# Residual add of the second layer moved from the output projection's PSUM accumulation to Pool and VectorE, with the evacuation and store semaphores recounted

A Trainium2 kernel in raw Bass, reviewed for correctness before it was run.

## The reference

~~~python
import numpy as np
import jax
import jax.numpy as jnp
def _softmax(x, axis=-1):
    return jax.nn.softmax(x, axis=axis)
def _gelu(x):
    return jax.nn.gelu(x, approximate=True)
def _silu(x):
    return jax.nn.silu(x)
def _sigmoid(x):
    return jax.nn.sigmoid(x)
def _layernorm(x, axis=-1, eps=1e-05):
    m = jnp.mean(x, axis=axis, keepdims=True)
    v = jnp.var(x, axis=axis, keepdims=True)
    return (x - m) / jnp.sqrt(v + eps)
def _scatter_add(tgt, idx, src, axis=0):
    return tgt.at[idx].add(src)
def _segment_sum(src, seg, n):
    return jax.ops.segment_sum(src, seg, n)
kernel_name = 'mk_seq_preln_d1_jaxref_r8_8495e8'
def setup_inputs(seed: int=0):
    np.random.seed(seed)
    _w = jnp.asarray
    def _L0_attn_setup():
        import jax, jax.numpy as jnp
        import numpy as np
        DIM = 256
        DT_RANK = 64
        DIM_INNER = 256
        D_STATE = 32
        B_SZ = 4
        L = 256
        def _selective_scan(u, delta, A, Bm, Cm, D_param):
            def step(h, inp):
                delta_t, B_t, C_t, u_t = inp
                dA = jnp.exp(delta_t[:, :, None] * A[None])
                dBu = (delta_t * u_t)[:, :, None] * B_t[:, None, :]
                h = dA * h + dBu
                y_t = jnp.einsum('bdn,bn->bd', h, C_t)
                return (h, y_t)
            b = u.shape[0]
            h0 = jnp.zeros((b, A.shape[0], A.shape[1]), dtype=u.dtype)
            xs = (jnp.moveaxis(delta, 1, 0), jnp.moveaxis(Bm, 1, 0), jnp.moveaxis(Cm, 1, 0), jnp.moveaxis(u, 1, 0))
            _, ys = jax.lax.scan(step, h0, xs)
            y = jnp.moveaxis(ys, 0, 1)
            return y + u * D_param[None, None, :]
        key = jax.random.key(seed)
        ks = jax.random.split(key, 6)
        x = jax.random.normal(ks[0], (B_SZ, L, DIM), dtype=jnp.float32)
        z = jax.random.normal(ks[1], (B_SZ, L, DIM_INNER), dtype=jnp.float32)
        W_bc = jax.random.normal(ks[2], (DT_RANK + 2 * D_STATE, DIM), dtype=jnp.float32) * DIM ** (-0.5)
        W_dt = jax.random.normal(ks[3], (DIM_INNER, DT_RANK), dtype=jnp.float32) * DT_RANK ** (-0.5)
        b_dt = jax.random.normal(ks[4], (DIM_INNER,), dtype=jnp.float32) * 0.1
        A_log = jnp.log(jnp.tile(jnp.arange(1, D_STATE + 1, dtype=jnp.float32), (DIM_INNER, 1)))
        D_param = jnp.ones((DIM_INNER,), dtype=jnp.float32)
        return {'x': x, 'z': z, 'W_bc': W_bc, 'W_dt': W_dt, 'b_dt': b_dt, 'A_log': A_log, 'D_param': D_param}
    _L0_attn_in = _L0_attn_setup()
    def _L0_ffn_setup():
        import jax, jax.numpy as jnp
        import numpy as np
        L, B, D = (256, 1, 256)
        H = 16
        DK, DV = (D // 2, D)
        HDK, HDV = (DK // H, DV // H)
        RATIO = 2
        BASE = 10000.0
        EPS = 1e-05
        def _apply_rotary(x, cos, sin):
            d2 = x.shape[-1] // 2
            x1, x2 = (x[..., :d2], x[..., d2:])
            return jnp.concatenate([x1 * cos - x2 * sin, x2 * cos + x1 * sin], axis=-1)
        key = jax.random.key(seed)
        ks = jax.random.split(key, 8)
        s = 0.02
        return {'x': jax.random.normal(ks[0], (L, B, D), jnp.float32), 'conv_w': jax.random.normal(ks[1], (D, 2), jnp.float32) * 0.5, 'Wq': jax.random.normal(ks[2], (D, DK), jnp.float32) * s, 'Wk': jax.random.normal(ks[3], (D, DK), jnp.float32) * s, 'Wv': jax.random.normal(ks[4], (D, DV), jnp.float32) * s, 'Wg': jax.random.normal(ks[5], (D, DV), jnp.float32) * s, 'router_w': jax.random.normal(ks[6], (H, HDV, RATIO), jnp.float32) * s, 'Wout': jax.random.normal(ks[7], (DV, D), jnp.float32) * s}
    _L0_ffn_in = _L0_ffn_setup()
    _d = {'L0_attn_x': _L0_attn_in['x'], 'L0_attn_z': _L0_attn_in['z'], 'L0_attn_W_bc': _L0_attn_in['W_bc'], 'L0_attn_W_dt': _L0_attn_in['W_dt'], 'L0_attn_b_dt': _L0_attn_in['b_dt'], 'L0_attn_A_log': _L0_attn_in['A_log'], 'L0_attn_D_param': _L0_attn_in['D_param'], 'L0_ffn_conv_w': _L0_ffn_in['conv_w'], 'L0_ffn_Wq': _L0_ffn_in['Wq'], 'L0_ffn_Wk': _L0_ffn_in['Wk'], 'L0_ffn_Wv': _L0_ffn_in['Wv'], 'L0_ffn_Wg': _L0_ffn_in['Wg'], 'L0_ffn_router_w': _L0_ffn_in['router_w'], 'L0_ffn_Wout': _L0_ffn_in['Wout']}
    _x0 = _d['L0_attn_x']
    _d['L0_attn_x'] = jax.random.normal(jax.random.fold_in(jax.random.key(seed), 1), (4, 1024, 256), dtype=_x0.dtype)
    del _x0
    return _d
def reference(L0_attn_x, L0_attn_z, L0_attn_W_bc, L0_attn_W_dt, L0_attn_b_dt, L0_attn_A_log, L0_attn_D_param, L0_ffn_conv_w, L0_ffn_Wq, L0_ffn_Wk, L0_ffn_Wv, L0_ffn_Wg, L0_ffn_router_w, L0_ffn_Wout):
    def _L0_attn_ref(x, z, W_bc, W_dt, b_dt, A_log, D_param):
        import jax, jax.numpy as jnp
        import numpy as np
        DIM = 256
        DT_RANK = 64
        DIM_INNER = 256
        D_STATE = 32
        B_SZ = 4
        L = 256
        def _selective_scan(u, delta, A, Bm, Cm, D_param):
            def step(h, inp):
                delta_t, B_t, C_t, u_t = inp
                dA = jnp.exp(delta_t[:, :, None] * A[None])
                dBu = (delta_t * u_t)[:, :, None] * B_t[:, None, :]
                h = dA * h + dBu
                y_t = jnp.einsum('bdn,bn->bd', h, C_t)
                return (h, y_t)
            b = u.shape[0]
            h0 = jnp.zeros((b, A.shape[0], A.shape[1]), dtype=u.dtype)
            xs = (jnp.moveaxis(delta, 1, 0), jnp.moveaxis(Bm, 1, 0), jnp.moveaxis(Cm, 1, 0), jnp.moveaxis(u, 1, 0))
            _, ys = jax.lax.scan(step, h0, xs)
            y = jnp.moveaxis(ys, 0, 1)
            return y + u * D_param[None, None, :]
        A = -jnp.exp(A_log)
        deltaBC = jnp.einsum('bld,od->blo', x, W_bc)
        dt_r = deltaBC[..., :DT_RANK]
        Bm = deltaBC[..., DT_RANK:DT_RANK + D_STATE]
        Cm = deltaBC[..., DT_RANK + D_STATE:]
        dt = jnp.einsum('blr,dr->bld', dt_r, W_dt)
        delta = jax.nn.softplus(dt + b_dt[None, None, :])
        y = _selective_scan(x, delta, A, Bm, Cm, D_param)
        return y
    def _L0_ffn_ref(x, conv_w, Wq, Wk, Wv, Wg, router_w, Wout):
        import jax, jax.numpy as jnp
        import numpy as np
        L, B, D = (256, 1, 256)
        H = 16
        DK, DV = (D // 2, D)
        HDK, HDV = (DK // H, DV // H)
        RATIO = 2
        BASE = 10000.0
        EPS = 1e-05
        def _apply_rotary(x, cos, sin):
            d2 = x.shape[-1] // 2
            x1, x2 = (x[..., :d2], x[..., d2:])
            return jnp.concatenate([x1 * cos - x2 * sin, x2 * cos + x1 * sin], axis=-1)
        x = jnp.transpose(x, (1, 0, 2))
        b, l, d = x.shape
        x_prev = jnp.pad(x, ((0, 0), (1, 0), (0, 0)))[:, :l]
        x = jax.nn.silu(x_prev * conv_w[:, 0] + x * conv_w[:, 1])
        q = jax.nn.silu(x @ Wq)
        k = x @ Wk
        v = x @ Wv
        g = x @ Wg
        q = q.reshape(b, l, H, HDK).transpose(0, 2, 1, 3)
        k = k.reshape(b, l, H, HDK).transpose(0, 2, 1, 3)
        v = v.reshape(b, l, H, HDV).transpose(0, 2, 1, 3)
        inv_freq = 1.0 / BASE ** (jnp.arange(0, HDK, 2, dtype=jnp.float32) / HDK)
        freqs = jnp.arange(l, dtype=jnp.float32)[:, None] * inv_freq[None, :]
        cos, sin = (jnp.cos(freqs), jnp.sin(freqs))
        q = _apply_rotary(q, cos, sin)
        k = _apply_rotary(k, cos, sin)
        logits = jnp.einsum('bhld,hdr->bhlr', v, router_w)
        scores = jax.nn.softmax(logits, axis=-1)
        onehot = jax.nn.one_hot(jnp.argmax(scores, axis=-1), RATIO, dtype=scores.dtype)
        masked_scores = scores * onehot
        masked_ind = onehot
        sum_ind = jnp.cumsum(masked_ind, axis=2)
        norm = jnp.where(sum_ind > 0, 1.0 / jnp.maximum(sum_ind, 1.0), 0.0)[..., None]
        q_exp = q[:, :, :, None, :] * masked_scores[..., None] * norm
        k_exp = k[:, :, :, None, :] * masked_ind[..., None]
        q_exp = q_exp.reshape(b, H, l, RATIO * HDK)
        k_exp = k_exp.reshape(b, H, l, RATIO * HDK)
        qk = jnp.einsum('bhld,bhmd->bhlm', q_exp, k_exp) * HDK ** (-0.5)
        mask = jnp.tril(jnp.ones((l, l), dtype=qk.dtype))
        qk = qk * mask
        o = jnp.einsum('bhlm,bhmd->bhld', qk, v)
        o = o.transpose(0, 2, 1, 3)
        mu = jnp.mean(o, axis=-1, keepdims=True)
        var = jnp.var(o, axis=-1, keepdims=True)
        o = (o - mu) / jnp.sqrt(var + EPS)
        out = jax.nn.silu(g) * o.reshape(b, l, d)
        out = out @ Wout
        return jnp.transpose(out, (1, 0, 2))
    x = L0_attn_x
    x = x + _L0_attn_ref(_layernorm(x, axis=-1), L0_attn_z, L0_attn_W_bc, L0_attn_W_dt, L0_attn_b_dt, L0_attn_A_log, L0_attn_D_param)
    x = x + _L0_ffn_ref(_layernorm(x, axis=-1), L0_ffn_conv_w, L0_ffn_Wq, L0_ffn_Wk, L0_ffn_Wv, L0_ffn_Wg, L0_ffn_router_w, L0_ffn_Wout)
    return x
_drawn_inputs = setup_inputs
def setup_inputs(seed=0):
    import zlib
    import numpy as np
    out = dict(_drawn_inputs(seed))
    spreads = {'L0_attn_D_param': (1.0, 0.2)}
    factors = {'L0_ffn_conv_w': 8.0,
     'L0_ffn_Wq': 8.0,
     'L0_ffn_Wk': 8.0,
     'L0_ffn_Wv': 8.0,
     'L0_ffn_Wg': 8.0,
     'L0_ffn_router_w': 8.0,
     'L0_ffn_Wout': 8.0}
    for name, (base, spread) in spreads.items():
        noise = np.random.default_rng([zlib.crc32(name.encode()), seed]).standard_normal(out[name].shape)
        drawn = base * np.exp(spread * noise) if base else spread * noise
        out[name] = jnp.asarray(drawn.astype(out[name].dtype))
    for name, factor in factors.items():
        out[name] = (out[name] * factor).astype(out[name].dtype)
    return out
~~~

## The kernel before

This version passed the check below.

Parts that the change does not touch are left out, as marked.

~~~python
import math
from contextlib import ExitStack
import concourse.bass as bass
from concourse import mybir
F32 = mybir.dt.float32
BF16 = mybir.dt.bfloat16
ALU = mybir.AluOpType
ACT = mybir.ActivationFunctionType
AX = mybir.AxisListType
B, L, D, N, R = 4, 1024, 256, 32, 64
P = 128
EPS = 1e-5
LT = L // P
TC = 32
TS = 16
CHUNKS = L // TC
SUBS = TC // TS
GROUPS = 4
GD = D // GROUPS
DQ, DG = 4, D // 4
UNIT_DG = 4
UNITS = DG // UNIT_DG
STEPS = SUBS * GROUPS
UNITS_PER_STEP = UNITS // STEPS
TERMS = 6
PARTS = 3
MOVING_PART = (0, 0, 0, 1, 1, 2)
COPIES = ((0, 3), (3, 2), (5, 1))
STATION_PART = (0, 1, 2, 0, 1, 0)
ROWS = DQ * TERMS * B
QROWS = TERMS * B
DU_COLS = TC // 4 * D
BANK = 512
H, HK, HV = 16, 8, 16
DK = H * HK
TURNS = 4
COL_V, COL_K = 0, D
COL_DIFF = COL_K + TURNS * DK
COL_Q = COL_DIFF + H
COL_G = COL_Q + DK
WCOLS = COL_G + D
ROPE_BASE = 10000.0
# ... lines 43 to 47 left out
def build(nc, x, W_bc, W_dt, b_dt, A_log, D_param, conv_w, Wq, Wk, Wv, Wg, router_w, Wout, out):
    ctx = ExitStack()
    with ctx:
        def sb(name, shape, dt=F32):
            return ctx.enter_context(nc.sbuf_tensor(name, shape, dt))
        def sem(name):
            return ctx.enter_context(nc.semaphore(name))
        def scratch(name, shape, dt):
            return nc.dram_tensor(name, shape, dt).ap()
# ... lines 57 to 62 left out
        SLOT = 1024
        NSLOT = 24
# ... lines 65 to 67 left out
        CHUNK_ELEMS = D * TC
# ... lines 69 to 77 left out
        y_rows = [sb(f"y_rows{k}", [P, D]) for k in range(2)]
        ident = sb("ident", [P, P])
        pacer = sb("pacer", [P, 1])
        zeros = sb("zeros", [P, GD])
        own_batch = sb("own_batch", [P, B])
        psum = ctx.enter_context(nc.psum_tensor("psum", [P, 8 * BANK], F32))
        def bank(i, n=1):
            return psum[:, i * BANK:(i + n) * BANK]
        names = """own_made b_filled a_sta_zeroed c_sta_zeroed carried wv_sum wv_mean
            wv_centred weights_loaded ident_zeroed ident_ready zeros_ready wT_psum wT_ready a_exp a_neg a_hi
            a_res a_mid a_stored a_sta_loaded ones_ready stats_done var_done veps_ready rstd_ready xn_ready
            xnT_psum xnT_ready dT_psum dT_ready dtr_psum bc_psum dtr_ready c_ready dt_psum sp_abs sp_exp sp_ln delta_ready
            du_ready dhi_ready dres_ready dmid_ready dlo_ready uhi_ready ures_ready umid_ready ulo_ready
            bhi_ready bres_ready bmid_ready blo_ready xd_ready base_ready half_ready args_ready exp_done
            b_ready carry_ready decay_reset scan_done contract_done cpad_ready y_evac fw_loaded
            rd_ready wvT_psum wvT_ready wvd_psum wvd_ready tables_ready f_turned f_turn
            f_x1 f_stats f_aggr f_veps f_rstd f_shift
            f_xn f_xnT f_tap f_conv f_xcT f_proj_v f_proj_q f_proj_k0 f_proj_k1 f_proj_k23 f_proj_g f_q f_g f_df f_th
            f_qk_prod f_qkd f_ind f_eq f_cnt f_rcp f_sm f_wt f_cf f_av f_av_sum f_sq f_sumsq f_wt2 f_gvar f_seed
            f_square f_slope f_newton f_root f_factor f_gscaled f_gated f_gT_psum f_gT f_outp f_evac""".split()
        S = {n: sem(n) for n in names}
        x_loaded = [sem(f"x_loaded{k}") for k in range(2)]
        b_stored = [sem(f"b_stored{k}") for k in range(2)]
        base_stored = [sem(f"base_stored{k}") for k in range(2)]
        delta_stored = [sem(f"delta_stored{k}") for k in range(2)]
        du_stored = [sem(f"du_stored{k}") for k in range(2)]
        md_loaded = [sem(f"md_loaded{k}") for k in range(2)]
        mu_loaded = [sem(f"mu_loaded{k}") for k in range(2)]
        y_stored = [sem(f"y_stored{k}") for k in range(2)]
        f_loaded = [sem(f"f_loaded{k}") for k in range(2)]
        out_stored = [sem(f"out_stored{k}") for k in range(2)]
        x_t = [slot(0), slot(1)]
        xn = [slot(2), slot(3)]
        xnT = [slot(4), slot(5)]
        dtr = [slot(6)[:, 0:512], slot(6)[:, 512:1024]]
# ... lines 113 to 139 left out
        FY = 6
# ... lines 141 to 149 left out
        AV_TMP = (None, 13 * SLOT, 12 * SLOT + 512, 12 * SLOT + 256)
# ... lines 151 to 156 left out
        def before(lt, k):
            return (lt - k) // 2
        def piped(eng, start, step, peeled=1, tail=2):
            start()
            for lt in range(2 * peeled):
# ... lines 162 to 165 left out
            for lt in range(LT - tail, LT):
                step(lt, lt % 2, 2 * peeled, LT - 1 - lt)
        def settle(eng):
            eng.wait_ge(S["weights_loaded"], 16 * 5)
        fw_t = delta_mov[0][:, :].bitcast(F32)
        fs_t = delta_mov[1][:, :].bitcast(F32)
        LH = B * H
        PAIR_OFF = (0, 4 * H, 7 * H, 9 * H)
        PAIRS_LH = 10 * H
        O_OUT = 2 * WCOLS
        O_WVT, O_CONV = O_OUT + 2 * D, O_OUT + 4 * D
        O_ROUTE, O_ROUTE_DIFF, O_RD = O_CONV + 4, O_CONV + 8, O_CONV + 12
        O_COS, O_SIN, O_HALF = O_RD + 32, O_RD + 48, O_RD + 64
# ... lines 179 to 188 left out
        O_IND, O_WT, O_EQ, O_CF, O_SUM, O_FACTOR, O_TURN = 192, 320, 448, 608, 768, 896, 2048
# ... lines 190 to 213 left out
        SCALE = HK ** -0.5
        NEWTON = 3
        FLOADS = 7
        def m_done(eng):
            for k in range(2):
                eng.wait_ge(y_stored[k], 16 * 4 * (CHUNKS // 2))
        def dims(t, off, *d):
            return sub(t, 0, P, off, *d)
        def load_f_weights(eng):
            ld = lambda dst, src: eng.dma_start(dst, src).then_inc(S["fw_loaded"], 16)
            wv = w_all.rearrange("p (h n) -> p h n", h=2)
            for w, o, n in ((Wq, COL_Q, DK), (Wk, COL_K + 3 * DK, DK), (Wv, COL_V, D), (Wg, COL_G, D)):
                ld(wv[:, :, o:o + n], w.rearrange("(h p) n -> p h n", p=P))
            ld(w_out.rearrange("p (h n) -> p h n", h=2), Wout.rearrange("(h p) n -> p h n", p=P))
            ld(conv.rearrange("p (h n) -> p h n", h=2), conv_w.rearrange("(h p) n -> p h n", p=P))
            ld(rt.rearrange("p (h n) -> p h n", h=2),
               dram(router_w, 0, (2, P), (2 * P, 2), (1, 2)))
        def f_load(eng, lt, k):
            for tile, source in ((fraw[k], y_d), (fbase[k], base_d)):
                eng.dma_start(tile.rearrange("p (b d) -> p b d", b=B),
                              dram(source, lt * (P * D), (D, P), (L * D, B), (1, D))).then_inc(f_loaded[k], 16)
        def phase_f_sync(eng):
            def load(lt):
                eng.wait_ge(S["f_x1"], lt - 1)
                f_load(eng, lt, lt % 2)
            load(2)
            m_done(eng)
            for lt in range(3, LT):
                load(lt)
            for lt in range(LT):
                eng.wait_ge(S["f_evac"], 2 * lt + 2)
                eng.dma_start(dram(out, lt * (P * D), (D, P), (L * D, B), (1, D)),
                              fout[lt % 2].rearrange("p (b d) -> p b d", b=B)).then_inc(out_stored[lt % 2], 16)
            for k in range(2):
                eng.wait_ge(out_stored[k], 16 * (LT // 2))
        def rope_table(pool, turn):
            for i in range(HK // 2):
                f = turn / ROPE_BASE ** (2 * i / HK)
                o = turn * (HK // 2) + i
                pool.memset(cos_t[:, o:o + 1], math.cos(f))
                ins = pool.memset(sin_t[:, o:o + 1], math.sin(f))
            ins.then_inc(S["tables_ready"], 1)
        def constants(pool):
            pool.memset(fhalf, -0.5)
            pool.memset(feq[:, PAIR_OFF[3]:PAIRS_LH], 1.0)
            pool.memset(fcnt[:, 3 * H:4 * H], 1.0).then_inc(S["tables_ready"], 1)
# ... lines 260 to 273 left out
        def turned_keys(pool, turn):
            hk = HK // 2
            keys = dims(fw_t, COL_K + 3 * DK, (WCOLS, 2), (hk, 2 * H), (1, hk))
            half = lambda t, j: t.rearrange("p (a h j i) -> p a h j i", a=2, j=2, i=hk)[:, :, :, j, :]
            mine = lambda j: dims(fw_t, COL_K + (3 - turn) * DK + j * hk, (WCOLS, 2), (HK, H), (1, hk))
            if turn == 1:
                pool.wait_ge(S["fw_loaded"], 16 * FLOADS)
                pool.wait_ge(S["tables_ready"], B + 1)
            for dst, table in ((turn_c, O_COS), (turn_s, O_SIN)):
                pool.tensor_tensor(dst.rearrange("p (a h i) -> p a h i", a=2, i=hk), keys,
                                   dims(fw_t, table + turn * hk, (0, 2), (0, 2 * H), (1, hk)), ALU.mult)\
                    .then_inc(S["f_turn"], 1)
            pool.wait_ge(S["f_turn"], 2 * turn)
            pool.tensor_tensor(mine(0), half(turn_c, 0), half(turn_s, 1), ALU.add)
            pool.tensor_tensor(mine(1), half(turn_c, 1), half(turn_s, 0), ALU.subtract).then_inc(S["f_turned"], 1)
        def phase_f_pool(pool):
            def x1(lt):
                pool.wait_ge(f_loaded[lt % 2], 32 * (lt // 2 + 1))
                if lt >= FY:
                    pool.wait_ge(S["f_outp"], lt - FY + 1)
                pool.tensor_tensor(fy[lt % FY], fraw[lt % 2], fbase[lt % 2], ALU.add).then_inc(S["f_x1"], 1)
            def rstds(lt):
                pool.wait_ge(S["f_veps"], lt + 1)
                if lt >= 2:
                    pool.wait_ge(S["f_xn"], lt - 1)
                pool.tensor_tensor(frstd[lt % 2], fveps, fhalf, ALU.pow).then_inc(S["f_rstd"], 1)
            def gates(lt):
                pool.wait_ge(S["f_factor"], lt + 1)
                pool.wait_ge(S["f_g"], 2 * lt + 2)
                g = fg[lt % 2].rearrange("p (c e) -> p c e", e=HV)
                pool.tensor_tensor(g, g, dims(fs_t, O_FACTOR, (1, LH), (0, HV)), ALU.mult).then_inc(S["f_gscaled"], 1)
            def values(lt):
                o = fo[lt % 2]
                for m in range(1, B):
                    pool.wait_ge(S["f_av"], B * lt + m + 1)
                    if m > 1:
                        pool.wait_ge(S["f_av_sum"], 3 * lt + m - 1)
                    n = (B - m) * D
                    pool.tensor_tensor(o[:, 0:n], o[:, 0:n], arena[:, AV_TMP[m]:AV_TMP[m] + n], ALU.add)\
                        .then_inc(S["f_av_sum"], 1)
            x1(0)
            x1(1)
            for i in range(-2, LT + 1):
                if i + 2 < LT:
                    rstds(i + 2)
                if 2 <= i + 3 < LT:
                    x1(i + 3)
                if 0 <= i - 1 < LT:
                    gates(i - 1)
                if 0 <= i < LT:
                    values(i)
        def routing_columns(pe):
            pe.wait_ge(S["fw_loaded"], 16 * FLOADS)
            pe.wait_ge(S["exp_done"], CHUNKS * UNITS)
            for a in range(2):
                for h in range(2):
                    tr = nc.tensor.transpose(bank(4)[:, (a * 2 + h) * P:(a * 2 + h + 1) * P],
                                             w_all[:, h * WCOLS + COL_V + a * P:h * WCOLS + COL_V + (a + 1) * P],
                                             ident[:, :])
            tr.then_inc(S["wvT_psum"], 1)
            pe.wait_ge(S["wvT_ready"], 1)
            pe.wait_ge(S["rd_ready"], 4)
            for h in range(2):
                for a in range(2):
                    mm = nc.tensor.matmul(bank(5)[:, h * H:(h + 1) * H], wvT[:, (a * 2 + h) * P:(a * 2 + h + 1) * P],
                                          rd[:, a * H:(a + 1) * H], start=(a == 0), stop=(a == 1))
            mm.then_inc(S["wvd_psum"], 1)
        K1_DF, K0_DF = 3 * DK, 3 * DK + H
        K3_DF, K2_AT = DK, DK + H
        def phase_f_pe(pe):
            def transposes(lt):
# ... lines 345 to 348 left out
                for h in range(2):
                    for b in range(B):
                        o = (h * B + b) * P
                        tr = nc.tensor.transpose(psum[:, o:o + P], fxn[:, b * D + h * P:b * D + (h + 1) * P],
                                                 ident[:, :])
                    tr.then_inc(S["f_xnT"], 1)
            def project(lt, b, at, col, n):
                for h in range(2):
                    xc = fxcT[lt % 2][:, (h * B + b) * P:(h * B + b + 1) * P]
                    mm = nc.tensor.matmul(psum[:, at:at + n], xc, w_all[:, h * WCOLS + col:h * WCOLS + col + n],
                                          start=(h == 0), stop=(h == 1))
                return mm
# ... lines 361 to 389 left out
            def gates_23(lt):
                pe.wait_ge(S["f_qk_prod"], B * lt + 4)
                pe.wait_ge(S["f_df"], 2 * lt + 2)
                for b in (2, 3):
                    mm = project(lt, b, 5 * BANK + (3 - b) * D, COL_G, D)
                mm.then_inc(S["f_proj_g"], 1)
            def values(lt):
                if lt:
                    pe.wait_ge(S["f_av"], B * lt)
                for b in range(B):
                    mm = project(lt, b, 2 * BANK + b * D, COL_V, D)
                mm.then_inc(S["f_proj_v"], 1)
            def gate_transposes(lt):
                pe.wait_ge(S["f_gated"], lt + 1)
                if lt:
                    pe.wait_ge(S["f_evac"], 2 * lt)
                else:
                    pe.wait_ge(S["y_evac"], CHUNKS)
                for h in range(2):
                    for p in range(B):
                        o = 6 * BANK + (h * B + B - 1 - p) * P
                        tr = nc.tensor.transpose(psum[:, o:o + P], fgt[:, p * D + h * P:p * D + (h + 1) * P],
                                                 ident[:, :])
                    tr.then_inc(S["f_gT_psum"], 1)
            def output(lt):
                pe.wait_ge(S["f_gT"], 2 * lt + 2)
                for half in range(2):
                    nc.tensor.matmul(bank(6 + half), ident[:, :], fy[lt % FY][:, half * BANK:(half + 1) * BANK],
                                     start=True, stop=False, skip_group_check=True)
                for b in range(B):
                    for h in range(2):
                        mm = nc.tensor.matmul(psum[:, 6 * BANK + b * D:6 * BANK + (b + 1) * D],
                                              fgT[:, (h * B + b) * P:(h * B + b + 1) * P],
                                              w_out[:, h * D:(h + 1) * D], start=False, stop=(h == 1),
                                              skip_group_check=True)
                mm.then_inc(S["f_outp"], 1)
            for i in range(-1, LT + 2):
                main, ahead, done = 0 <= i < LT, i + 1 < LT, 0 <= i - 2
                if done:
                    gate_transposes(i - 2)
                if main:
                    keys_23(i)
                if ahead:
                    transposes(i + 1)
                if main:
                    gates_01(i)
                    gates_23(i)
                if done:
                    output(i - 2)
                if ahead:
# ... lines 440 to 443 left out
        def copy_routing_columns(act):
            act.wait_ge(S["wvT_psum"], 1)
            nc.scalar.copy(wvT, bank(4)).then_inc(S["wvT_ready"], 1)
            act.wait_ge(S["wvd_psum"], 1)
            nc.scalar.copy(dims(fw_t, COL_DIFF, (WCOLS, 2), (1, H)),
                           bank(5)[:, 0:2 * H].rearrange("p (a h) -> p a h", a=2)).then_inc(S["wvd_ready"], 1)
        def phase_f_act(act):
            def normalise(lt):
# ... lines 452 to 454 left out
                for b in range(B):
                    ins = nc.scalar.activation(fxn[:, b * D:(b + 1) * D], fy[lt % FY][:, b * D:(b + 1) * D],
                                               ACT.Identity, bias=fshift[lt % 2][:, b:b + 1],
                                               scale=frstd[lt % 2][:, b:b + 1])
# ... lines 459 to 469 left out
            def query_silu(lt):
                act.wait_ge(S["f_proj_q"], lt + 1)
                if lt:
                    act.wait_ge(S["f_qk_prod"], B * lt)
                nc.scalar.activation(fq, bank(4), ACT.Silu).then_inc(S["f_q"], 1)
            def routing(lt):
                act.wait_ge(S["f_proj_k1"], lt + 1)
# ... lines 477 to 479 left out
                act.wait_ge(S["f_qk_prod"], B * lt + 2)
                nc.scalar.copy(fdf[:, 2 * H:4 * H], bank(4)[:, K1_DF:K1_DF + 2 * H]).then_inc(S["f_df"], 1)
                act.wait_ge(S["f_proj_k23"], lt + 1)
                nc.scalar.copy(fdf[:, 0:2 * H].rearrange("p (a h) -> p a h", a=2),
                               dims(psum, 5 * BANK + K3_DF, (K2_AT + 2 * DK - K3_DF, 2), (1, H)))\
                    .then_inc(S["f_df"], 1)
# ... lines 486 to 488 left out
                nc.scalar.activation(fabs, fabs, ACT.Tanh).then_inc(S["f_th"], 1)
            def gate_silu(lt, half):
                act.wait_ge(S["f_proj_g"], 2 * lt + half + 1)
                if lt >= 2 and half == 0:
                    act.wait_ge(S["f_gated"], lt - 1)
                nc.scalar.activation(fg[lt % 2][:, (1 - half) * BANK:(2 - half) * BANK], bank(4 + half), ACT.Silu)\
                    .then_inc(S["f_g"], 1)
            def squares(lt):
                act.wait_ge(S["f_av_sum"], 3 * lt + 3)
                if lt:
                    act.wait_ge(S["f_sumsq"], lt)
                nc.scalar.activation(fsq, fo[lt % 2], ACT.Square).then_inc(S["f_sq"], 1)
            def gT_copies(lt):
                for h in range(2):
                    act.wait_ge(S["f_gT_psum"], 2 * lt + h + 1)
                    if lt and h == 0:
                        act.wait_ge(S["f_outp"], lt)
                    nc.scalar.copy(fgT[:, h * BANK:(h + 1) * BANK], bank(6 + h)).then_inc(S["f_gT"], 1)
            def evacuate(lt):
                act.wait_ge(S["f_outp"], lt + 1)
                if lt >= 2:
                    act.wait_ge(out_stored[lt % 2], 16 * (lt // 2))
                for half in range(2):
                    nc.scalar.copy(fout[lt % 2][:, half * BANK:(half + 1) * BANK], bank(6 + half))\
                        .then_inc(S["f_evac"], 1)
            for i in range(-1, LT + 2):
                main, ahead, done = 0 <= i < LT, i + 1 < LT, 0 <= i - 2
                if ahead:
                    normalise(i + 1)
                if done:
                    gT_copies(i - 2)
                if main:
                    routing(i)
                if ahead:
                    taps(i + 1)
                if main:
                    gate_silu(i, 0)
                    gate_silu(i, 1)
                if ahead:
                    conv_silu(i + 1)
                if done:
                    evacuate(i - 2)
                if ahead:
                    query_silu(i + 1)
                if main:
                    squares(i)
        def phase_f_dve(dve):
            V = nc.vector
            def centre_v_columns():
                dve.wait_ge(S["fw_loaded"], 16 * FLOADS)
                dve.wait_ge(S["wvT_psum"], 1)
                wv_heads = dims(fw_t, COL_V, (WCOLS, 2), (HV, H), (1, HV))
                head_means = dims(fs_t, O_SUM, (H, 2), (1, H), (0, HV))
                V.tensor_reduce(fsum[0][:, 0:2 * H].rearrange("p (a h) -> p a h", a=2), wv_heads, AX.X, ALU.add)\
                    .then_inc(S["wv_sum"], 1)
                dve.wait_ge(S["wv_sum"], 1)
# ... lines 545 to 548 left out
            def statistics(lt):
                dve.wait_ge(S["f_x1"], lt + 1)
                for b in range(B):
                    ins = V.bn_stats(fstats[:, 6 * b:6 * b + 6], fy[lt % FY][:, b * D:(b + 1) * D])
                ins.then_inc(S["f_stats"], 1)
                dve.wait_ge(S["f_stats"], lt + 1)
# ... lines 555 to 558 left out
                dve.wait_ge(S["f_aggr"], lt + 1)
                V.tensor_scalar(fveps, fmv[:, 1:8:2], EPS, None, ALU.add).then_inc(S["f_veps"], 1)
            def shift(lt):
                dve.wait_ge(S["f_rstd"], lt + 1)
                V.scalar_tensor_tensor(out=fshift[lt % 2], in0=fmv[:, 0:7:2], scalar=-1.0, in1=frstd[lt % 2],
                                       op0=ALU.mult, op1=ALU.mult).then_inc(S["f_shift"], 1)
            def conv_tap(lt, h):
                dve.wait_ge(S["f_tap"], 2 * lt + h + 1)
                later = fxc[:, h * BANK + P:(h + 1) * BANK]
                V.scalar_tensor_tensor(out=later, in0=bank(h)[:, 0:3 * P], scalar=conv[:, 2 * h:2 * h + 1],
                                       in1=later, op0=ALU.mult, op1=ALU.add).then_inc(S["f_conv"], 1)
            K_AT = (5 * BANK, 4 * BANK, 5 * BANK + K2_AT, 5 * BANK)
            def qk_product(lt, m):
# ... lines 572 to 600 left out
            def best_score(lt):
                dve.wait_ge(S["f_th"], 2 * lt + 2)
                V.tensor_scalar(fsm, fabs, 0.5 * SCALE, 0.5 * SCALE, ALU.mult, ALU.add).then_inc(S["f_sm"], 1)
            def one_over_count(lt):
                dve.wait_ge(S["f_cnt"], 3 * lt + 3)
# ... lines 606 to 638 left out
            def variance_eps(lt):
                dve.wait_ge(S["f_gvar"], 2 * lt + 1)
                V.tensor_scalar(fgv, fgv, EPS, None, ALU.add).then_inc(S["f_gvar"], 1)
            v_bits, y_bits = fgv.bitcast(mybir.dt.int32), fgr.bitcast(mybir.dt.int32)
            def seed_shift(lt):
                dve.wait_ge(S["f_gvar"], 2 * lt + 2)
                V.tensor_scalar(y_bits, v_bits, 1, None, ALU.logical_shift_right).then_inc(S["f_seed"], 1)
            def seed(lt):
                dve.wait_ge(S["f_seed"], 2 * lt + 1)
                V.tensor_scalar(y_bits, y_bits, -1.0, float(0x5F3759DF), ALU.mult, ALU.add).then_inc(S["f_seed"], 1)
            def newton_square(lt, n):
                if n == 0:
                    dve.wait_ge(S["f_seed"], 2 * lt + 2)
                else:
                    dve.wait_ge(S["f_newton"], (NEWTON - 1) * lt + n)
                V.tensor_tensor(fnt, fgr, fgr, ALU.mult).then_inc(S["f_square"], 1)
            def newton_slope(lt, n):
                dve.wait_ge(S["f_square"], NEWTON * lt + n + 1)
                V.scalar_tensor_tensor(out=fnt, in0=fnt, scalar=-0.5, in1=fgv, op0=ALU.mult, op1=ALU.mult)\
                    .then_inc(S["f_slope"], 1)
            def newton_step(lt, n):
                dve.wait_ge(S["f_slope"], NEWTON * lt + n + 1)
                V.scalar_tensor_tensor(out=fgr, in0=fnt, scalar=1.5, in1=fgr, op0=ALU.add, op1=ALU.mult)\
                    .then_inc(S["f_newton"], 1)
            def weighted_root(lt):
                V.tensor_tensor(fyw, fgr, fwt[lt % 2], ALU.mult).then_inc(S["f_root"], 1)
            def factor(lt):
                dve.wait_ge(S["f_slope"], NEWTON * lt + NEWTON)
                dve.wait_ge(S["f_root"], lt + 1)
                if lt:
                    dve.wait_ge(S["f_gscaled"], lt)
                V.scalar_tensor_tensor(out=ffactor, in0=fnt, scalar=1.5, in1=fyw, op0=ALU.add, op1=ALU.mult)\
                    .then_inc(S["f_factor"], 1)
            def gated(lt):
                dve.wait_ge(S["f_gscaled"], lt + 1)
                if lt:
                    dve.wait_ge(S["f_gT_psum"], 2 * lt)
                V.tensor_tensor(fgt, fo[lt % 2], fg[lt % 2], ALU.mult).then_inc(S["f_gated"], 1)
            dve.wait_ge(S["tables_ready"], B + 1)
            for i in range(-2, LT + 1):
                main, last = 0 <= i < LT, 0 <= i - 1
                stats, conv_next = i + 2 < LT, 0 <= i + 1 < LT
                if main:
                    qk_product(i, 0)
                    qk_product(i, 1)
                if stats:
                    statistics(i + 2)
                if i == -2:
                    shift(0)
                    centre_v_columns()
                if last:
                    weight_squared(i - 1)
                    sums_of_squares(i - 1)
                if main:
# ... lines 693 to 696 left out
                    qk_sums(i)
                if stats and i > -2:
                    shift(i + 2)
                if last:
# ... lines 701 to 738 left out
                if main:
                    weight(i)
                if last:
                    newton_square(i - 1, 2)
                    weighted_root(i - 1)
                    newton_slope(i - 1, 2)
                if main:
                    av_product(i, 0)
                if last:
                    factor(i - 1)
                if main:
                    for m in range(1, B):
                        av_product(i, m)
                if last:
                    gated(i - 1)
        block = ctx.enter_context(nc.Block())
        def tiles(eng, count, body):
            body(0, True, False)
            with eng.Fori(1, count - 1) as it:
                body(it, False, False)
            body(count - 1, False, True)
        dp_view = lambda h: dparts[h].rearrange("p (s n) -> p s n", s=3)
        up_view = lambda h: uparts[h].rearrange("p (s n) -> p s n", s=3)
        bp_view = lambda h: bparts[h].rearrange("p (s n) -> p s n", s=3)
        PAIRS = LT // 2
        MD_LOADS = DQ * PARTS
        MU_LOADS = 4 + SUBS
        def p_done(eng):
            for k in range(2):
                eng.wait_ge(b_stored[k], 16 * TERMS * PAIRS)
                eng.wait_ge(delta_stored[k], 16 * 2 * PARTS * PAIRS)
                eng.wait_ge(du_stored[k], 16 * TERMS * PAIRS)
                eng.wait_ge(base_stored[k], 16 * PAIRS)
        @block.sync
        def _(sp_):
# ... lines 774 to 783 left out
            sp_.dma_start(bdt_row.rearrange("p (q d) -> p q d", q=DQ), dram(b_dt, 0, (0, 1), (1, DQ), (DQ, DG)),
                          allow_slow_non_contiguous=True).then_inc(S["weights_loaded"], 16)
            load_x(1, 1)
            sp_.wait_ge(S["zeros_ready"], 1)
# ... lines 788 to 897 left out
        def _(pool):
            pool.memset(ident[:, :], 0.0).then_inc(S["ident_zeroed"], 1)
            pool.wait_ge(S["ident_zeroed"], 1)
            pool.affine_select(out=ident[:, :], in_=ident[:, :], compare_op=ALU.not_equal, fill=1.0,
# ... lines 902 to 919 left out
            def bases(lt, k, seen):
# ... lines 921 to 927 left out
                pool.wait_ge(S["xd_ready"], lt + 1)
                pool.tensor_tensor(base[k], base[k], x_t[k], ALU.add).then_inc(S["base_ready"], 1)
            def start():
                rstds(0, 0)
# ... lines 932 to 951 left out
            pool.wait_ge(S["c_sta_zeroed"], 2)
            pool.wait_ge(S["c_ready"], LT)
            pool.wait_ge(S["own_made"], 3)
            def m_pair(it, first, last):
                for k in range(2):
# ... lines 957 to 965 left out
                    for s in range(SUBS):
                        for g in range(GROUPS):
                            G = c * STEPS + s * GROUPS + g
# ... lines 969 to 999 left out
        def _(pe):
# ... lines 1001 to 1066 left out
            pe.wait_ge(S["a_sta_loaded"], 16 * DQ * B)
            pe.wait_ge(S["delta_ready"], LT)
            def decay_args(c, k, u, started):
                if started:
# ... lines 1071 to 1091 left out
            for u in range(UNITS):
                mm = decay_args(0, 0, u, u >= 2)
            pe.wait_ge(S["c_ready"], LT)
            pe.wait_ge(S["blo_ready"], LT)
            def m_pair(it, first, last):
                for k in range(2):
# ... lines 1098 to 1101 left out
                    for s in range(SUBS):
                        for g in range(GROUPS):
                            step = s * GROUPS + g
                            G = c * STEPS + step
# ... lines 1106 to 1138 left out
        def _(act):
            act.wait_ge(S["wT_psum"], 1)
            nc.scalar.copy(w_bcT, bank(6)[:, 0:256]).then_inc(S["wT_ready"], 1)
            nc.scalar.copy(w_dtT.rearrange("p (q d) -> p q d", q=DQ),
                           sub(psum, 0, R, 6 * BANK + 256, (1, DQ), (DQ, DG))).then_inc(S["wT_ready"], 1)
            nc.scalar.activation(a_neg, a_log_n, ACT.Exp).then_inc(S["a_exp"], 1)
            def xnTs(lt, k, seen):
                for h in range(2):
                    act.wait_ge(S["xnT_psum"], 2 * lt + h + 1)
                    if seen == 2 and h == 0:
                        act.wait_ge(S["bc_psum"], lt - 1)
                    nc.scalar.copy(xnT[k][:, h * BANK:(h + 1) * BANK], bank(h)).then_inc(S["xnT_ready"], 1)
            def projections(lt, k, seen):
                act.wait_ge(S["dtr_psum"], lt + 1)
                if seen == 2:
                    act.wait_ge(S["dt_psum"], lt - 1)
                nc.scalar.copy(dtr[k][0:R, :], bank(2)[0:R, :]).then_inc(S["dtr_ready"], 1)
                act.wait_ge(S["bc_psum"], lt + 1)
                nc.scalar.copy(c_all[:, bass.ds(lt * P, P)], bank(3)[:, 0:P]).then_inc(S["c_ready"], 1)
            def start():
                xnTs(0, 0, 0)
                act.wait_ge(S["ones_ready"], 1)
                projections(0, 0, 0)
            def step(lt, k, seen, more):
                act.wait_ge(S["dt_psum"], lt + 1)
                if seen:
                    act.wait_ge(S["delta_ready"], lt)
                nc.scalar.activation(sp, bank(4, 2), ACT.Abs).then_inc(S["sp_abs"], 1)
                act.wait_ge(S["sp_abs"], lt + 1)
                nc.scalar.activation(sp, sp, ACT.Exp, scale=-1.0).then_inc(S["sp_exp"], 1)
# ... lines 1169 to 1176 left out
                for h in range(2):
                    act.wait_ge(S["dT_psum"], 2 * lt + h + 1)
                    nc.scalar.copy(deltaT[k][:, h * BANK:(h + 1) * BANK], bank(7)).then_inc(S["dT_ready"], 1)
                act.wait_ge(S["dT_ready"], 2 * lt + 2)
                if seen == 2:
                    act.wait_ge(delta_stored[k], 16 * 2 * PARTS * before(lt, k))
                nc.scalar.copy(dp_view(k)[:, 0], deltaT[k]).then_inc(S["dhi_ready"], 1)
                act.wait_ge(S["dres_ready"], lt + 1)
                nc.scalar.copy(dp_view(k)[:, 1], dres).then_inc(S["dmid_ready"], 1)
            piped(act, start, step)
            act.wait_ge(S["du_ready"], LT)
            act.wait_ge(S["base_ready"], LT)
            def exps(c, k, u):
                act.wait_ge(S["args_ready"], c * UNITS + u + 1)
# ... lines 1191 to 1194 left out
            for u in range(UNITS):
                exps(0, 0, u)
            act.wait_ge(S["dlo_ready"], LT)
            act.wait_ge(S["ulo_ready"], LT)
            for k in range(2):
                act.wait_ge(base_stored[k], 16 * PAIRS)
# ... lines 1201 to 1224 left out
            act.wait_ge(y_stored[1], 64 * (CHUNKS // 2 - 1))
            nc.scalar.copy(y_rows[1][:, :], bank(7)[:, 0:D]).then_inc(S["y_evac"], 1)
            phase_f_act(act)
        @block.vector
        def _(dve):
# ... lines 1230 to 1232 left out
            ZERO_AT = {3: du_mov[0], 2: delta_mov[1], 1: du_mov[1]}
            def statistics(lt, k):
# ... lines 1235 to 1246 left out
                nc.vector.tensor_scalar(veps[:, 4 * k:4 * k + 4], mv[:, 8 * k + 1:8 * k + 8:2], EPS, None,
                                        ALU.add).then_inc(S["veps_ready"], 1)
            def normalise(lt, k, seen):
                xv = x_t[k].rearrange("p (b d) -> p b d", b=B)
# ... lines 1251 to 1292 left out
            def step(lt, k, seen, more):
# ... lines 1294 to 1298 left out
                nc.vector.scalar_tensor_tensor(out=delta[k], in0=bank(4, 2), scalar=0.0, in1=sp,
                                               op0=ALU.max, op1=ALU.add).then_inc(S["delta_ready"], 1)
                dve.wait_ge(S["delta_ready"], lt + 1)
                nc.vector.tensor_tensor(du[k].rearrange("p (b d q) -> p b d q", b=B, q=DQ),
# ... lines 1303 to 1328 left out
            def m_pair(it, first, last):
                for k in range(2):
                    c = 2 * it + k
                    for s in range(SUBS):
                        if first and k == 0 and s == 1:
                            p_done(dve)
                        for g in range(GROUPS):
                            step = s * GROUPS + g
                            G = c * STEPS + step
# ... lines 1338 to 1346 left out
                            nc.vector.tensor_tensor_scan(
                                state[s][:, seg], decay[k][:, (s * D + g * GD) * TS:(s * D + (g + 1) * GD) * TS],
                                psum[:, 2 * (step % 2) * BANK:(2 * (step % 2) + 2) * BANK], 0.0,
                                ALU.mult, ALU.add).then_inc(S["scan_done"], 1)
            tiles(dve, CHUNKS // 2, m_pair)
            phase_f_dve(dve)
_INS = ["L0_attn_x", "L0_attn_W_bc", "L0_attn_W_dt", "L0_attn_b_dt", "L0_attn_A_log", "L0_attn_D_param",
        "L0_ffn_conv_w", "L0_ffn_Wq", "L0_ffn_Wk", "L0_ffn_Wv", "L0_ffn_Wg", "L0_ffn_router_w", "L0_ffn_Wout"]
def kernel(**inputs):
# ... lines 1356 to 1360 left out
    for name in _INS:
        a = _np.ascontiguousarray(inputs[name])
        arrays[f"in_{name}"] = a
        args.append(nc.dram_tensor(f"in_{name}", a.shape, F32, kind="ExternalInput").ap())
    out = nc.dram_tensor("out_0", (B, L, D), F32, kind="ExternalOutput").ap()
# ... lines 1366 to 1369 left out
~~~

## The change

The residual `fy` was added by two identity matmuls that opened each output accumulation; the change removes them so that TensorE does only the projection. ScalarE now evacuates both output banks in one copy, and Pool adds `fy` to `fout` in SBUF one tile behind the rest of its work. For the last tile, VectorE adds `fy` straight out of PSUM, which shortens the tail. A new semaphore `f_out` tells the sync engine that a tile is complete, and `f_evac` now counts once per tile.

~~~diff
--- before.py
+++ after.py
@@ -93,9 +93,9 @@
             rd_ready wvT_psum wvT_ready wvd_psum wvd_ready tables_ready f_turned f_turn
             f_x1 f_stats f_aggr f_veps f_rstd f_shift
             f_xn f_xnT f_tap f_conv f_xcT f_proj_v f_proj_q f_proj_k0 f_proj_k1 f_proj_k23 f_proj_g f_q f_g f_df f_th
             f_qk_prod f_qkd f_ind f_eq f_cnt f_rcp f_sm f_wt f_cf f_av f_av_sum f_sq f_sumsq f_wt2 f_gvar f_seed
-            f_square f_slope f_newton f_root f_factor f_gscaled f_gated f_gT_psum f_gT f_outp f_evac""".split()
+            f_square f_slope f_newton f_root f_factor f_gscaled f_gated f_gT_psum f_gT f_outp f_evac f_out""".split()
         S = {n: sem(n) for n in names}
         x_loaded = [sem(f"x_loaded{k}") for k in range(2)]
         b_stored = [sem(f"b_stored{k}") for k in range(2)]
         base_stored = [sem(f"base_stored{k}") for k in range(2)]
@@ -240,9 +240,9 @@
             m_done(eng)
             for lt in range(3, LT):
                 load(lt)
             for lt in range(LT):
-                eng.wait_ge(S["f_evac"], 2 * lt + 2)
+                eng.wait_ge(S["f_out"], lt + 1)
                 eng.dma_start(dram(out, lt * (P * D), (D, P), (L * D, B), (1, D)),
                               fout[lt % 2].rearrange("p (b d) -> p b d", b=B)).then_inc(out_stored[lt % 2], 16)
             for k in range(2):
                 eng.wait_ge(out_stored[k], 16 * (LT // 2))
@@ -288,10 +288,8 @@
             pool.tensor_tensor(mine(1), half(turn_c, 1), half(turn_s, 0), ALU.subtract).then_inc(S["f_turned"], 1)
         def phase_f_pool(pool):
             def x1(lt):
                 pool.wait_ge(f_loaded[lt % 2], 32 * (lt // 2 + 1))
-                if lt >= FY:
-                    pool.wait_ge(S["f_outp"], lt - FY + 1)
                 pool.tensor_tensor(fy[lt % FY], fraw[lt % 2], fbase[lt % 2], ALU.add).then_inc(S["f_x1"], 1)
             def rstds(lt):
                 pool.wait_ge(S["f_veps"], lt + 1)
                 if lt >= 2:
@@ -310,8 +308,11 @@
                         pool.wait_ge(S["f_av_sum"], 3 * lt + m - 1)
                     n = (B - m) * D
                     pool.tensor_tensor(o[:, 0:n], o[:, 0:n], arena[:, AV_TMP[m]:AV_TMP[m] + n], ALU.add)\
                         .then_inc(S["f_av_sum"], 1)
+            def residual(lt):
+                pool.wait_ge(S["f_evac"], lt + 1)
+                pool.tensor_tensor(fout[lt % 2], fout[lt % 2], fy[lt % FY], ALU.add).then_inc(S["f_out"], 1)
             x1(0)
             x1(1)
             for i in range(-2, LT + 1):
                 if i + 2 < LT:
@@ -321,8 +322,10 @@
                 if 0 <= i - 1 < LT:
                     gates(i - 1)
                 if 0 <= i < LT:
                     values(i)
+                if 0 <= i - 2:
+                    residual(i - 2)
         def routing_columns(pe):
             pe.wait_ge(S["fw_loaded"], 16 * FLOADS)
             pe.wait_ge(S["exp_done"], CHUNKS * UNITS)
             for a in range(2):
@@ -401,9 +404,9 @@
                 mm.then_inc(S["f_proj_v"], 1)
             def gate_transposes(lt):
                 pe.wait_ge(S["f_gated"], lt + 1)
                 if lt:
-                    pe.wait_ge(S["f_evac"], 2 * lt)
+                    pe.wait_ge(S["f_evac"], lt)
                 else:
                     pe.wait_ge(S["y_evac"], CHUNKS)
                 for h in range(2):
                     for p in range(B):
@@ -412,17 +415,13 @@
                                                  ident[:, :])
                     tr.then_inc(S["f_gT_psum"], 1)
             def output(lt):
                 pe.wait_ge(S["f_gT"], 2 * lt + 2)
-                for half in range(2):
-                    nc.tensor.matmul(bank(6 + half), ident[:, :], fy[lt % FY][:, half * BANK:(half + 1) * BANK],
-                                     start=True, stop=False, skip_group_check=True)
                 for b in range(B):
                     for h in range(2):
                         mm = nc.tensor.matmul(psum[:, 6 * BANK + b * D:6 * BANK + (b + 1) * D],
                                               fgT[:, (h * B + b) * P:(h * B + b + 1) * P],
-                                              w_out[:, h * D:(h + 1) * D], start=False, stop=(h == 1),
-                                              skip_group_check=True)
+                                              w_out[:, h * D:(h + 1) * D], start=(h == 0), stop=(h == 1))
                 mm.then_inc(S["f_outp"], 1)
             for i in range(-1, LT + 2):
                 main, ahead, done = 0 <= i < LT, i + 1 < LT, 0 <= i - 2
                 if done:
@@ -507,11 +506,9 @@
             def evacuate(lt):
                 act.wait_ge(S["f_outp"], lt + 1)
                 if lt >= 2:
                     act.wait_ge(out_stored[lt % 2], 16 * (lt // 2))
-                for half in range(2):
-                    nc.scalar.copy(fout[lt % 2][:, half * BANK:(half + 1) * BANK], bank(6 + half))\
-                        .then_inc(S["f_evac"], 1)
+                nc.scalar.copy(fout[lt % 2], bank(6, 2)).then_inc(S["f_evac"], 1)
             for i in range(-1, LT + 2):
                 main, ahead, done = 0 <= i < LT, i + 1 < LT, 0 <= i - 2
                 if ahead:
                     normalise(i + 1)
@@ -525,9 +522,9 @@
                     gate_silu(i, 0)
                     gate_silu(i, 1)
                 if ahead:
                     conv_silu(i + 1)
-                if done:
+                if done and i - 2 < LT - 1:
                     evacuate(i - 2)
                 if ahead:
                     query_silu(i + 1)
                 if main:
@@ -673,8 +670,13 @@
                 dve.wait_ge(S["f_gscaled"], lt + 1)
                 if lt:
                     dve.wait_ge(S["f_gT_psum"], 2 * lt)
                 V.tensor_tensor(fgt, fo[lt % 2], fg[lt % 2], ALU.mult).then_inc(S["f_gated"], 1)
+            def last_residual():
+                lt = LT - 1
+                dve.wait_ge(S["f_outp"], lt + 1)
+                dve.wait_ge(out_stored[lt % 2], 16 * (lt // 2))
+                V.tensor_tensor(fout[lt % 2], fy[lt % FY], bank(6, 2), ALU.add).then_inc(S["f_out"], 1)
             dve.wait_ge(S["tables_ready"], B + 1)
             for i in range(-2, LT + 1):
                 main, last = 0 <= i < LT, 0 <= i - 1
                 stats, conv_next = i + 2 < LT, 0 <= i + 1 < LT
@@ -750,8 +752,9 @@
                     for m in range(1, B):
                         av_product(i, m)
                 if last:
                     gated(i - 1)
+            last_residual()
         block = ctx.enter_context(nc.Block())
         def tiles(eng, count, body):
             body(0, True, False)
             with eng.Fori(1, count - 1) as it:
~~~

## The check

The check is the build for the chip, then a run in the instruction-level simulator with its race detector on. The run must end, and the outputs must be finite and agree with the reference within bounds. The ways it can end:

A. it passes
B. a data race: two accesses to the same memory (SBUF, PSUM or DRAM) that nothing orders, a PSUM bank conflict among them
C. a semaphore race: a wait that different increments can meet, or an increment or clear that is not ordered with a wait and can change what the wait sees
D. deadlock or hang: instructions wait on each other for ever, whether the build finds the cycle, the simulator stops, or the run times out
E. NaN or inf turns up in an output or on the way
F. wrong values: finite, but they differ from the reference by more than the check allows
G. a read of memory that was never written or still holds another tile's data, or an access out of bounds
H. the build refuses the kernel: no space, an operand or instruction that the hardware rules do not allow, or a check of the builder such as low-precision accumulation
I. the chip stops the program with an error

## The review, before the run

**`f_out`, the least trusted place.** Two engines increment it.
- Pool's `residual(i - 2)` runs for i = 2..8, so tiles 0..6 give seven increments. DVE's `last_residual` gives one more for tile 7.
- Sync waits `eng.wait_ge(S["f_out"], lt + 1)`. A count does not say which engine raised it, so DVE's increment must come after Pool's seventh.
- `last_residual` waits `f_outp >= 8` and `out_stored[1] >= 16 * 3`. The second covers stores 1, 3 and 5, hence `f_out >= 6`. Waits 1 to 6 are therefore met by Pool alone.
- The first wait leads back through `output(7)`, `gT_copies(7)` and `gate_transposes(7)` to `f_evac >= 7` and `f_gated >= 8`. `f_evac >= 7` is also what `residual(6)` waits for, so the two are siblings. `f_gated >= 8` leads to Pool's `gates(7)`, which stands before `residual(6)` in Pool's program. Nothing on DVE's path follows `residual(6)`.
- Six Pool increments plus DVE's one make 7. Sync's wait for tile 6 can pass on that, and the store would read `fout[0]` while Pool still adds into it.
- In time Pool probably wins. Its add covers 1024 columns, about 2.3 µs at the Trainium skill's GPSIMD rate. The other path has eight transposes, two copies and eight fp32 matmuls. The values would then be right, but the order rests on duration only. A detector that asks which increments can meet a wait should object. A DVE wait for `f_out >= LT - 1` is missing.

**`fy` reuse.** `x1` lost its `f_outp` wait.
- `x1(6)` runs at Pool i = 3 and `residual(0)` at i = 2, so the read and the overwrite are in one queue on the same partitions. `x1(7)` after `residual(1)` is the same.
- The earlier ACT and DVE readers are covered by `residual`'s `f_evac` wait, which lies downstream of `normalise` and `statistics`.
- `residual` reading Pool's own `x1` output is ordered through the same chain.

**`fout`.** ACT writes and Pool adds after `f_evac >= lt + 1`. The store follows `f_out`, and the next `evacuate` waits on `out_stored`. For tile 7, DVE writes `fout[1]` after store 5. This is safe except for tile 6's store above.

**`f_evac` counts.** `evacuate` runs for tiles 0..6, giving seven. `gate_transposes(lt)` waits for `lt`, at most 7, and `residual` for at most 7. These match.

**PSUM banks 6 and 7.**
- Transposes wait for the previous evacuation, and output matmuls wait for both `f_gT` copies.
- DVE's final read waits for `f_outp >= 8`, and ACT's last read of these banks is `gT_copies(7)`, which precedes that.
- Each b group is closed before the next `start=(h == 0)`. The next start clears bits of the bank but not the data of the finished group.

**Deadlock.**
- Pool stops at `residual(0)` in i = 2 until ACT's `evacuate(0)` in i = 2. Everything that needs from Pool (`rstds(4)`, `x1(5)`, `gates(1)`, `values(2)`) is already issued.
- `evacuate(2)` at ACT i = 4 needs store 0, hence `residual(0)` at Pool i = 2.
- Sync issues load 7 after `x1(5)`, which precedes `residual(0)` in Pool's queue. No cycle was found.

**Operands.** `bank(6, 2)` spans two banks for ACT and DVE, as `bank(4, 2)` already does. DVE has one PSUM input. Pool touches SBUF only. One more semaphore brings the visible lists to about 143 of the 256 on the core, of which some are reserved.

**Numerics.** The residual is one fp32 add after the projection instead of before it, which is harmless. All of `fout` is written before it is read.

Chances: A 14%, B 8%, C 71%, D 2%, E 0.5%, F 2%, G 0.5%, H 1.5%, I 0.5%.

Forecast: C

## The result

The version failed with a data race.

~~~text
RaceCondition: Single-core race (core 0)
WRITE(arena) without proper synchronization with prior op READ(arena) which is Pool instruction #674, but this WRITE is only synchronized with Pool instructions through #672.
Prior Instruction I-1342 :  PL TensorTensor wait:S[f_evac]>=1 out=[dt.float32@arena_set+21504:[[24576, 128], [1, 1024]]] in=[dt.float32@arena_set+21504:[[24576, 128], [1, 1024]], dt.float32@arena_set:[[24576, 128], [1, 1024]]] op=AluOpType.add  update:S[f_out]++1
Current Instruction I-1347 :  PL TensorTensor wait:S[f_loaded0]>=128 out=[dt.float32@arena_set:[[24576, 128], [1, 1024]]] in=[dt.float32@du_mov0_set:[[4096, 128], [1, 1024]], dt.float32@du_mov0_set+2048:[[4096, 128], [1, 1024]]] op=AluOpType.add  update:S[f_x1]++1
~~~

## The repair

A later version passed the same check. Against the failing version:

~~~diff
--- before.py
+++ after.py
@@ -88,19 +88,19 @@
             a_res a_mid a_stored a_sta_loaded ones_ready stats_done var_done veps_ready rstd_ready xn_ready
             xnT_psum xnT_ready dT_psum dT_ready dtr_psum bc_psum dtr_ready c_ready dt_psum sp_abs sp_exp sp_ln delta_ready
             du_ready dhi_ready dres_ready dmid_ready dlo_ready uhi_ready ures_ready umid_ready ulo_ready
             bhi_ready bres_ready bmid_ready blo_ready xd_ready base_ready half_ready args_ready exp_done
             b_ready carry_ready decay_reset scan_done contract_done cpad_ready y_evac fw_loaded
             rd_ready wvT_psum wvT_ready wvd_psum wvd_ready tables_ready f_turned f_turn
             f_x1 f_stats f_aggr f_veps f_rstd f_shift
             f_xn f_xnT f_tap f_conv f_xcT f_proj_v f_proj_q f_proj_k0 f_proj_k1 f_proj_k23 f_proj_g f_q f_g f_df f_th
             f_qk_prod f_qkd f_ind f_eq f_cnt f_rcp f_sm f_wt f_cf f_av f_av_sum f_sq f_sumsq f_wt2 f_gvar f_seed
-            f_square f_slope f_newton f_root f_factor f_gscaled f_gated f_gT_psum f_gT f_outp f_evac f_out""".split()
+            f_square f_slope f_newton f_root f_factor f_gscaled f_gated f_gT_psum f_gT f_outp f_evac f_out f_last_out""".split()
         S = {n: sem(n) for n in names}
         x_loaded = [sem(f"x_loaded{k}") for k in range(2)]
         b_stored = [sem(f"b_stored{k}") for k in range(2)]
         base_stored = [sem(f"base_stored{k}") for k in range(2)]
         delta_stored = [sem(f"delta_stored{k}") for k in range(2)]
         du_stored = [sem(f"du_stored{k}") for k in range(2)]
         md_loaded = [sem(f"md_loaded{k}") for k in range(2)]
         mu_loaded = [sem(f"mu_loaded{k}") for k in range(2)]
         y_stored = [sem(f"y_stored{k}") for k in range(2)]
@@ -235,19 +235,22 @@
         def phase_f_sync(eng):
             def load(lt):
                 eng.wait_ge(S["f_x1"], lt - 1)
                 f_load(eng, lt, lt % 2)
             load(2)
             m_done(eng)
             for lt in range(3, LT):
                 load(lt)
             for lt in range(LT):
-                eng.wait_ge(S["f_out"], lt + 1)
+                if lt < LT - 1:
+                    eng.wait_ge(S["f_out"], lt + 1)
+                else:
+                    eng.wait_ge(S["f_last_out"], 1)
                 eng.dma_start(dram(out, lt * (P * D), (D, P), (L * D, B), (1, D)),
                               fout[lt % 2].rearrange("p (b d) -> p b d", b=B)).then_inc(out_stored[lt % 2], 16)
             for k in range(2):
                 eng.wait_ge(out_stored[k], 16 * (LT // 2))
         def rope_table(pool, turn):
             for i in range(HK // 2):
                 f = turn / ROPE_BASE ** (2 * i / HK)
                 o = turn * (HK // 2) + i
                 pool.memset(cos_t[:, o:o + 1], math.cos(f))
@@ -283,18 +286,20 @@
                 pool.tensor_tensor(dst.rearrange("p (a h i) -> p a h i", a=2, i=hk), keys,
                                    dims(fw_t, table + turn * hk, (0, 2), (0, 2 * H), (1, hk)), ALU.mult)\
                     .then_inc(S["f_turn"], 1)
             pool.wait_ge(S["f_turn"], 2 * turn)
             pool.tensor_tensor(mine(0), half(turn_c, 0), half(turn_s, 1), ALU.add)
             pool.tensor_tensor(mine(1), half(turn_c, 1), half(turn_s, 0), ALU.subtract).then_inc(S["f_turned"], 1)
         def phase_f_pool(pool):
             def x1(lt):
                 pool.wait_ge(f_loaded[lt % 2], 32 * (lt // 2 + 1))
+                if lt >= FY:
+                    pool.wait_ge(S["f_out"], lt - FY + 1)
                 pool.tensor_tensor(fy[lt % FY], fraw[lt % 2], fbase[lt % 2], ALU.add).then_inc(S["f_x1"], 1)
             def rstds(lt):
                 pool.wait_ge(S["f_veps"], lt + 1)
                 if lt >= 2:
                     pool.wait_ge(S["f_xn"], lt - 1)
                 pool.tensor_tensor(frstd[lt % 2], fveps, fhalf, ALU.pow).then_inc(S["f_rstd"], 1)
             def gates(lt):
                 pool.wait_ge(S["f_factor"], lt + 1)
                 pool.wait_ge(S["f_g"], 2 * lt + 2)
@@ -669,19 +674,19 @@
             def gated(lt):
                 dve.wait_ge(S["f_gscaled"], lt + 1)
                 if lt:
                     dve.wait_ge(S["f_gT_psum"], 2 * lt)
                 V.tensor_tensor(fgt, fo[lt % 2], fg[lt % 2], ALU.mult).then_inc(S["f_gated"], 1)
             def last_residual():
                 lt = LT - 1
                 dve.wait_ge(S["f_outp"], lt + 1)
                 dve.wait_ge(out_stored[lt % 2], 16 * (lt // 2))
-                V.tensor_tensor(fout[lt % 2], fy[lt % FY], bank(6, 2), ALU.add).then_inc(S["f_out"], 1)
+                V.tensor_tensor(fout[lt % 2], fy[lt % FY], bank(6, 2), ALU.add).then_inc(S["f_last_out"], 1)
             dve.wait_ge(S["tables_ready"], B + 1)
             for i in range(-2, LT + 1):
                 main, last = 0 <= i < LT, 0 <= i - 1
                 stats, conv_next = i + 2 < LT, 0 <= i + 1 < LT
                 if main:
                     qk_product(i, 0)
                     qk_product(i, 1)
                 if stats:
                     statistics(i + 2)
~~~

## Which parts matter

Each of these was run through the same check:

- only the part of the repair at lines 97 to 97 (from `f_square f_slope f_newton f_root f_factor f_gscaled f_gated f_gT_psum `) of the failing version: failed with a data race, as before
- only the part of the repair at lines 292 to 292 (from `pool.tensor_tensor(fy[lt % FY], fraw[lt % 2], fbase[lt % 2], ALU.add).`) of the failing version: failed with a semaphore race ("SemaphoreRace: DVE (I-6033) increments semaphore 222:f_out from 7 to 8 and is not ordered after SP (I-736)'s wait for it >= 7, which can be met by Pool (I-1427) (incremented it to 7) and also by this update: on hardware the wait may pass after either.")
- the repair without its part at lines 244 to 244 (from `eng.wait_ge(S["f_out"], lt + 1)`) of the failing version: deadlocked ("DeadlockException: Deadlock detected! / simulate(): machine quiescent with 5 timeline(s) still parked — deadlock: /   core 0 I-6040: parked on SemWait { wait: SyncWait { sync_type: semaphore, id: 97, ant_name: Some("barrier_Pool_Activation_PE_DVE_SP_release"), wait_mode: sem_ge_imm, wait_value: Some(1), wait_reg: None }, receive_overhead_ns: 4 }")
- the repair without its part at lines 292 to 292 (from `pool.tensor_tensor(fy[lt % FY], fraw[lt % 2], fbase[lt % 2], ALU.add).`) of the failing version: failed with a data race, as before
- the repair without its part at lines 678 to 678 (from `V.tensor_tensor(fout[lt % 2], fy[lt % FY], bank(6, 2), ALU.add).then_i`) of the failing version: failed with a semaphore race ("SemaphoreRace: DVE (I-6033) increments semaphore 222:f_out from 7 to 8 and is not ordered after SP (I-736)'s wait for it >= 7, which can be met by Pool (I-1427) (incremented it to 7) and also by this update: on hardware the wait may pass after either.")

## Why

**The two instructions.** The prior one waits `S[f_evac]>=1`, reads `arena_set` at offsets 21504 and 0, and raises `f_out`. It is `residual(0)`: `pool.wait_ge(S["f_evac"], lt + 1)` gives 1 only for tile 0. The current one waits `S[f_loaded0]>=128`, writes `arena_set` at offset 0, and raises `f_x1`. It is `x1(6)`, since `32 * (lt // 2 + 1)` is 128 for lt = 6 on the even buffer. With `FY = 6`, `fy[6 % 6]` is `fy[0]`, so `x1(6)` overwrites the tile that `residual(0)` reads.

**What had ordered them.** Before the change, the late reader of `fy` was TensorE's identity matmul, and `pool.wait_ge(S["f_outp"], lt - FY + 1)` held `x1` behind it. The change gave that read to Pool's own `residual` and deleted the wait. Program order remains: `residual(0)` closes trip i = 2, then `rstds(5)` and `x1(6)` open trip i = 3. The race detector does not take program order on Pool as proof that the read has finished. It wants a wait that leads back to that instruction's completion.

**Why "through #672".** No Pool wait between the two leads to `residual(0)`.
- `x1(6)` waits for `f_loaded[0]`. Load 6 was issued after `f_x1 >= 5`, that is `x1(4)`.
- `rstds(5)` waits `f_veps >= 6`, which leads back to `x1(5)`, and `f_xn >= 4`.
- The newest Pool completion that Pool has waited for is in `values(2)`. At m = 3 it waits `f_av_sum >= 3 * 2 + 3 - 1 = 8`, raised by m = 2.

If the tool numbers Pool's compute instructions consecutively, `residual(0)` is #674, m = 3 is #673 and m = 2 is #672, as printed.

**The repair.** It gives `x1` a reuse wait again, now on the new reader's semaphore: `if lt >= FY:` and `pool.wait_ge(S["f_out"], lt - FY + 1)`. `x1(6)` then waits for `residual(0)` to complete, and `x1(7)` for `residual(1)`. The runs show this to be the cure for the reported message: the repair without it fails with the data race as before, and with it alone the check reports a semaphore race instead. It is a real completion wait, so it does more than silence the check.

**The second fault.** With that line alone, the check fails with a semaphore race: DVE raises `f_out` from 7 to 8, unordered after SP's wait for 7. `last_residual` is ordered after six Pool increments only, by `out_stored[1] >= 48` and so store 5. On hardware DVE's increment could be the seventh and release tile 6's store early. The new semaphore `f_last_out` removes this.
- `.then_inc(S["f_last_out"], 1)` takes DVE off `f_out`. Without it the same semaphore race returns.
- Sync's branch for the last tile must follow. Without it the run deadlocks, because sync waits `f_out >= 8` for tile 7 and Pool raises it only seven times.
- The name added to the list only declares the semaphore. Alone, it leaves the data race.

None of these three parts touches the data race.

**Not settled.** Whether a DVE wait for `f_out >= LT - 1`, in place of the new semaphore, would pass together with the `x1` wait was not run.

## On a chip

For the reported pair, probably only the checker objects: both are elementwise over the same 128 partitions, and the Trainium skill's GPSIMD Engine Reference says each Q7 core serves its own 16 partitions and starts the next instruction when its share of the last is finished, its warning there being of reads of another core's partitions. No run on a chip is shown. The semaphore race behind it could do harm, since by the code tile 6's store may start before Pool's add into `fout[0]` is done.

## The review in hindsight

The review looked at the exact pair that failed and cleared it: "so the read and the overwrite are in one queue on the same partitions." It assumed, without checking, that the detector accepts program order on Pool. The kernel's own Pool code pointed the other way: `values` waits on Pool's own `f_av_sum` before the next in-place add, and `turned_keys` waits on Pool's own `f_turn`. Those are reads after writes, but they show that same-queue order was not relied on there. Listing the waits between `residual(0)` and `x1(6)` and asking which one leads to `residual(0)` would have found none.

The review's chosen fault was real. Its count of "Six Pool increments plus DVE's one make 7" is the semaphore race that the run with only the `x1` wait reports. It was second in line, so C was the wrong letter for the first failure.

Its deadlock, `f_evac` and `fout` counts are not contradicted by any run. The detector's objection to tile 6's store came as the semaphore race the review had described.

## What to carry to other kernels

When a tile's last reader moves to the engine that will overwrite the tile, do not just drop the reuse wait; unless a wait that leads back to the new reader's completion already stands between, put in such a wait or an explicit drain. This check reported two Pool instructions that only queue order separated.
When a second engine starts to raise an existing counter, check that its increment is ordered after every wait for a lower count or after all the increments that such a wait counts, or give it its own semaphore and move the matching wait with it.
One fault can hide another: here the semaphore race showed only once the data race was repaired.
